# A change to a kernel

A Trainium2 kernel in Tile for eight cores. Each change is traced through the code before it is run; then its result is given, and at the end why.

## The inputs

From the reference program:

~~~python
kernel_name = 'mk_seq_postln_d1_jaxref_r4_942cfd'
~~~

The reference program's inputs, by name, type and shape, before any split over the cores:

~~~text
L0_attn_x: bfloat16 [4, 2048, 256]
L0_attn_sin: bfloat16 [1369, 16]
L0_attn_cos: bfloat16 [1369, 16]
L0_attn_w_qkv: bfloat16 [256, 768]
L0_attn_b_qkv: bfloat16 [768]
L0_attn_w_proj: bfloat16 [256, 256]
L0_attn_b_proj: bfloat16 [256]
L0_ffn_w_gate: bfloat16 [704, 256]
L0_ffn_w_up: bfloat16 [704, 256]
L0_ffn_w_down: bfloat16 [256, 704]
~~~

## The kernel

This version passes the check below. Lines that stand in the diff are not repeated here, as marked.

~~~python
import concourse.bass as bass
import concourse.tile as tile
from concourse import mybir
from concourse.masks import make_identity
F32 = mybir.dt.float32
BF16 = mybir.dt.bfloat16
I32 = mybir.dt.int32
ALU = mybir.AluOpType
ACTF = mybir.ActivationFunctionType
AX = mybir.AxisListType
N_TOK, C, H, DH = 2048, 256, 16, 16
N_ROPE = 1369
PREFIX = N_TOK - N_ROPE
OWN = N_TOK // 2
INTER = 704
GROUP = [list(range(8))]
ALL = ("core_a", "core_b", "hbm")
def input_shard_spec():
    return {
        "L0_attn_x": (("core_a", "core_b"), None, None),
        "L0_ffn_w_gate": (ALL, None),
        "L0_ffn_w_up": (ALL, None),
        "L0_ffn_w_down": (ALL, None),
    }
def kernel(tc, ins, outs):
    nc = tc.nc
    x = ins["L0_attn_x"]
    cos, sin = ins["L0_attn_cos"], ins["L0_attn_sin"]
    w_qkv, b_qkv = ins["L0_attn_w_qkv"], ins["L0_attn_b_qkv"]
    w_proj, b_proj = ins["L0_attn_w_proj"], ins["L0_attn_b_proj"]
    w_gate, w_up, w_down = ins["L0_ffn_w_gate"], ins["L0_ffn_w_up"], ins["L0_ffn_w_down"]
    out = outs[0]
    V, S, G, T, SY = nc.vector, nc.scalar, nc.gpsimd, nc.tensor, nc.sync
    from contextlib import ExitStack
    with ExitStack() as es:
        pool = lambda **k: es.enter_context(tc.tile_pool(**k))
        cst = pool(name="cst", bufs=1)
        dram = pool(name="dram", bufs=1, space=bass.MemoryType.DRAM)
        wk = pool(name="wk", bufs=2)
        pP = pool(name="pP", bufs=12)
        psS = es.enter_context(tc.psum_pool(name="psS", bufs=3))
        psO = es.enter_context(tc.psum_pool(name="psO", bufs=1))
# ... lines 43 to 223 stand in the diff
                    T.transpose(ps[:, (i * 2 + c) * 88 : (i * 2 + c + 1) * 88], gq[:, i, c * 128 : c * 128 + 128], ident[0:88, 0:88])
            for c in range(6):
                T.transpose(ps[:, 352 + c * 32 : 384 + c * 32], dq[:, c * 128 : c * 128 + 128], ident[0:32, 0:32])
# ... lines 227 to 245 stand in the diff
                for gi in range(2):
                    r = 32 * (2 * pr + gi)
                    kt = kt0 + k
                    T.matmul(
                        s[:, gi, k * Q : (k + 1) * Q],
# ... lines 251 to 285 stand in the diff
            V.reciprocal(rc[:], ps[:, :, :, 16])
            V.tensor_tensor(
# ... lines 288 to 311 stand in the diff
                    every_o[:].rearrange("p r t c -> p r (t c)"), obs[ci][:].rearrange("p t c -> p (t c)"),
# ... lines 313 to 409 stand in the diff
~~~

## The check

Each version is built for the chip and then run in the instruction-level simulator with its race detector on. The run must end, and the outputs must be finite and agree with the reference within bounds. A version can fail by a data race, a semaphore race, a deadlock, NaN or inf, wrong values, a read of memory that it has not written, or a refusal by the build. The simulator fills memory that was never written with NaN and refuses most reads of bytes that still belong to an earlier tile. Tile gives a tile its slot at its first write; tiles of one tag take their slots in the order in which the code first writes them, while other ready work may be reordered; a deadlock over slots is found when the kernel is built.

## Change 1, to the kernel above

~~~diff
--- before.py
+++ after.py
@@ -43,181 +43,182 @@
         psM = es.enter_context(tc.psum_pool(name="psM", bufs=1))
         pid = SY.partition_id()
         half = pid % 2
-        off_own = half * OWN
-        off_oth = (1 - half) * OWN
-        fill = cst.tile([97, 2, 112], BF16, name="fill")
-        V.memset(fill[:, 0], 1.0)
-        V.memset(fill[:, 1], 0.0)
-        cosP = dram.tile([N_TOK, DH], BF16, name="cosP")
-        sinP = dram.tile([N_TOK, DH], BF16, name="sinP")
-        for i, (tab, src) in enumerate(((cosP, cos), (sinP, sin))):
+        vpid = V.partition_id()
+        vhalf = vpid % 2
+        csn = cst.tile([128, 2, 16, DH], BF16, name="csn")
+        V.memset(csn[:, 0], 1.0)
+        V.memset(csn[:, 1], 0.0)
+        p0, j0 = PREFIX // 16, PREFIX % 16
+        for i, src in ((0, cos), (1, sin)):
             S.dma_start(
-                out=tab[0:PREFIX, :].flatten().rearrange("(p f) -> p f", p=97),
-                in_=fill[:, i],
+                out=csn[p0 + 1 : 128, i],
+                in_=src[16 - j0 : N_ROPE, :].rearrange("(p j) d -> p j d", j=16),
             )
-            S.dma_start(out=tab[PREFIX:N_TOK, :], in_=src[:, :])
+            S.dma_start(out=csn[p0 : p0 + 1, i, j0:16, :], in_=src[0 : 16 - j0, :].unsqueeze(0))
         xn = cst.tile([128, 16, C], BF16, name="xn")
-        for hf, off in ((0, off_own), (1, off_oth)):
-            for q in range(2):
-                SY.dma_start(
-                    out=xn[:, hf * 8 + q * 4 : hf * 8 + q * 4 + 4, :],
-                    in_=x[0, bass.ds(off, OWN), :].rearrange("(p j) c -> p j c", p=128)[
-                        :, q * 4 : q * 4 + 4, :
-                    ],
-                )
+        xv = x[0, :, :].rearrange("(p j) c -> p j c", j=16)
         wqkv = cst.tile([128, 2, 3 * C], BF16, name="wqkv")
-        S.dma_start(out=wqkv[:], in_=w_qkv[:, :].rearrange("(c p) n -> p c n", p=128))
+        wv_ = w_qkv[:, :].rearrange("(c p) n -> p c n", p=128)
+        for q in range(4):
+            hf = half if q < 2 else (1 - half)
+            SY.dma_start(
+                out=xn[:, q * 4 : q * 4 + 4, :],
+                in_=xv[:, bass.ds(hf * 8 + (q % 2) * 4, 4), :],
+            )
+            if q == 0:
+                S.dma_start(out=wqkv[:, :, 0 : 2 * C], in_=wv_[:, :, 0 : 2 * C])
         bqkv = cst.tile([1, 3 * C], BF16, name="bqkv")
         S.dma_start(out=bqkv[:], in_=b_qkv[:].unsqueeze(0))
-        csn = cst.tile([128, 2, 16, DH], BF16, name="csn")
-        for i, tab in ((0, cosP), (1, sinP)):
-            for hf, off in ((0, off_own), (1, off_oth)):
-                SY.dma_start(
-                    out=csn[:, i, hf * 8 : hf * 8 + 8, :],
-                    in_=tab[bass.ds(off, OWN), :].rearrange("(p j) d -> p j d", p=128),
-                )
+        S.dma_start(out=wqkv[:, :, 2 * C : 3 * C], in_=wv_[:, :, 2 * C : 3 * C])
         bv_bc = cst.tile([128, C], BF16, name="bv_bc")
-        G.dma_start(out=bv_bc[:], in_=b_qkv[2 * C : 3 * C].partition_broadcast(128))
+        SY.dma_start(out=bv_bc[:], in_=b_qkv[2 * C : 3 * C].partition_broadcast(128))
         bp_bc = cst.tile([128, C], BF16, name="bp_bc")
-        G.dma_start(out=bp_bc[:], in_=b_proj[:].partition_broadcast(128))
+        SY.dma_start(out=bp_bc[:], in_=b_proj[:].partition_broadcast(128))
         wp = cst.tile([128, 2, C], BF16, name="wp")
-        G.dma_start(out=wp[:], in_=w_proj[:, :].rearrange("(c p) n -> p c n", p=128))
+        SY.dma_start(out=wp[:], in_=w_proj[:, :].rearrange("(c p) n -> p c n", p=128))
         wgu = cst.tile([88, 2, C], BF16, name="wgu")
-        G.dma_start(out=wgu[:, 0, :], in_=w_gate[:, :])
-        G.dma_start(out=wgu[:, 1, :], in_=w_up[:, :])
+        SY.dma_start(out=wgu[:, 0, :], in_=w_gate[:, :])
+        SY.dma_start(out=wgu[:, 1, :], in_=w_up[:, :])
         wd = cst.tile([32, INTER], BF16, name="wd")
-        G.dma_start(out=wd[:], in_=w_down[:, :])
+        SY.dma_start(out=wd[:], in_=w_down[:, :])
+        es.enter_context(tc.manual_schedule(engines={
+            mybir.EngineType.PE, mybir.EngineType.Activation, mybir.EngineType.DVE, mybir.EngineType.Pool}))
+        ident = cst.tile([128, 128], BF16, name="ident")
+        make_identity(nc, ident[:])
         identf = cst.tile([128, 128], F32, name="identf")
-        make_identity(nc, identf[:])
-        ident = cst.tile([128, 128], BF16, name="ident")
-        V.tensor_copy(ident[:], identf[:])
         one1 = cst.tile([1, 1], BF16, name="one1")
-        V.memset(one1[:], 1.0)
+        G.memset(one1[:], 1.0)
+        warm = cst.tile([1, 1], F32, name="warm")
+        S.activation(warm[:], one1[:], ACTF.Exp)
         mhalf = cst.tile([128, 8], F32, name="mhalf")
-        G.memset(mhalf[:], -0.5)
-        dup = cst.tile([128, 4, 2, DH], BF16, name="dup")
-        dsum = cst.tile([128, 4, DH], BF16, name="dsum")
-        idv = ident[:].rearrange("p (g e d) -> p g e d", g=4, e=2)
-        V.tensor_tensor(out=dsum[:], in0=idv[:, :, 0, :], in1=idv[:, :, 1, :], op=ALU.add)
-        for e in range(2):
-            V.tensor_copy(dup[:, :, e, :], dsum[:])
-        wQK, bias_row = [], cst.tile([1, 2, H, 32], BF16, name="bias_row")
-        for i in range(2):
-            w = cst.tile([128, 2, H, 32], BF16, name=f"wqk{i}")
-            src = wqkv[:, :, i * C : (i + 1) * C].rearrange("p c (h d) -> p c h d", d=DH)
-            bsrc = bqkv[:, i * C : (i + 1) * C].rearrange("p (h d) -> p h d", d=DH)
-            for c in range(2):
-                V.tensor_copy(w[:, c, :, 0:16], src[:, c])
-                V.tensor_scalar(out=w[:, c, :, 16:24], in0=src[:, c, :, 8:16], scalar1=-1.0, scalar2=None, op0=ALU.mult)
-                V.tensor_copy(w[:, c, :, 24:32], src[:, c, :, 0:8])
-            G.tensor_copy(bias_row[:, i, :, 0:16], bsrc)
-            G.tensor_scalar(out=bias_row[:, i, :, 16:24], in0=bsrc[:, :, 8:16], scalar1=-1.0, scalar2=0.0, op0=ALU.mult, op1=ALU.add)
-            G.tensor_copy(bias_row[:, i, :, 24:32], bsrc[:, :, 0:8])
-            wQK.append(w)
-        bqk = cst.tile([128, 8], F32, name="bqk")
-        bps = psM.tile([128, 8], F32, name="bps", tag="M")
-        for i in range(2):
-            for hg in range(4):
-                T.matmul(
-                    bps[:, i * 4 + hg : i * 4 + hg + 1],
-                    lhsT=bias_row[:, i, hg * 4 : hg * 4 + 4, :].rearrange("p h e -> p (h e)"),
-                    rhs=one1[:], start=True, stop=True,
-                )
-        V.tensor_copy(bqk[:], bps[:])
         xT = [cst.tile([128, 2, 512], BF16, name=f"xT{i}") for i in range(4)]
         Tt = [cst.tile([128, 512], BF16, name=f"Tt{i}") for i in range(4)]
         KT = [[cst.tile([128, 512], BF16, name=f"KT{h}_{i}") for i in range(4)] for h in range(4)]
         QT = [[cst.tile([128, 512], BF16, name=f"QT{h}_{i}") for i in range(2)] for h in range(4)]
-        vA = [cst.tile([128, H, 32], BF16, name=f"vA{i}") for i in range(16)]
-        tn = cst.tile([128, 16, 4, 2, DH], BF16, name="tn")
-        for kt in range(16):
-            G.memset(vA[kt][:, :, 16:32], 0.0)
-            G.memset(vA[kt][:, :, 16:17], 1.0)
-        def ps_tile(early, shape, dt, name):
-            if early:
+        vA = [cst.tile([128, 4, H, 32], BF16, name=f"vA{i}") for i in range(4)]
+        tn = [cst.tile([128, 4, 4, 2, DH], BF16, name=f"tn{i}") for i in range(4)]
+        bx = cst.tile([128, 8, C], F32, name="bx")
+        bias_row = cst.tile([1, 2, H, 32], BF16, name="bias_row")
+        wQK = [cst.tile([128, 2, H, 32], BF16, name=f"wqk{i}") for i in range(2)]
+        bqk = cst.tile([128, 8], F32, name="bqk")
+        def spread(eng, dst, src):
+            eng.tensor_copy(dst[..., 0:16], src)
+            eng.tensor_scalar(out=dst[..., 16:24], in0=src[..., 8:16], scalar1=-1.0, scalar2=0.0, op0=ALU.mult, op1=ALU.add)
+            eng.tensor_copy(dst[..., 24:32], src[..., 0:8])
+        for i in range(2):
+            b_ = bqkv[:, i * C : (i + 1) * C].rearrange("p (h d) -> p h d", d=DH)
+            d_ = bias_row[:, i]
+            G.tensor_copy(d_[:, :, 0:16], b_)
+            G.tensor_scalar(out=d_[:, :, 16:24], in0=b_[:, :, 8:16], scalar1=-1.0, scalar2=0.0, op0=ALU.mult, op1=ALU.add)
+            G.tensor_copy(d_[:, :, 24:32], b_[:, :, 0:8])
+        G.tensor_copy(identf[:], ident[:])
+        G.memset(mhalf[:], -0.5)
+        for k in range(4):
+            G.memset(vA[k][:, :, :, 16:32], 0.0)
+            G.memset(vA[k][:, :, :, 16:17], 1.0)
+        def w_prep(i):
+            for c in range(2):
+                src = wqkv[:, c, i * C : (i + 1) * C].rearrange("p (h d) -> p h d", d=DH)
+                d_ = wQK[i][:, c]
+                V.tensor_copy(d_[:, :, 0:16], src)
+                V.tensor_scalar(out=d_[:, :, 16:24], in0=src[:, :, 8:16], scalar1=-1.0, scalar2=None, op0=ALU.mult)
+                V.tensor_copy(d_[:, :, 24:32], src[:, :, 0:8])
+        dup = cst.tile([128, 4, 2, DH], BF16, name="dup")
+        idv = ident[:].rearrange("p (g e d) -> p g e d", g=4, e=2)
+        for e in range(2):
+            V.tensor_tensor(out=dup[:, :, e, :], in0=idv[:, :, 0, :], in1=idv[:, :, 1, :], op=ALU.add)
+        def psum(slot, shape, dt, name):
+            if slot == "S":
                 return psS.tile(shape, dt, name=name, tag="S")
             return psM.tile(shape, dt, name=name, tag="M")
-        def do_xT(pc):
-            ps = ps_tile(True, [128, 2, 4, 128], BF16, "xps")
+        def tn_build(pc):
+            hf = vhalf if pc < 2 else (1 - vhalf)
+            for i in range(2):
+                V.tensor_copy(
+                    tn[pc][:, :, :, i, :],
+                    csn[:, i, bass.ds(hf * 8 + (pc % 2) * 4, 4), :].unsqueeze(2).to_broadcast([128, 4, 4, DH]),
+                )
+        def do_T(pc, eng, slot="S"):
+            ps = psum(slot, [128, 4, 128], BF16, "tps")
+            for j in range(4):
+                T.transpose(ps[:, j, :], tn[pc][:, j].rearrange("p g i d -> p (g i d)"), ident[:])
+            f = S.copy if eng == "S" else V.tensor_copy
+            f(Tt[pc][:], ps[:].rearrange("p j t -> p (j t)"))
+        def do_xT(pc, eng, slot="S"):
+            ps = psum(slot, [128, 2, 4, 128], BF16, "xps")
             for j in range(4):
                 for c in range(2):
                     T.transpose(ps[:, c, j, :], xn[:, pc * 4 + j, c * 128 : c * 128 + 128], ident[:])
-            V.tensor_copy(xT[pc][:], ps[:].rearrange("p c j t -> p c (j t)"))
-        def do_T(pc):
-            for i in range(2):
-                V.tensor_copy(
-                    tn[:, pc * 4 : pc * 4 + 4, :, i, :],
-                    csn[:, i, pc * 4 : pc * 4 + 4, :].unsqueeze(2).to_broadcast([128, 4, 4, DH]),
-                )
-            ps = ps_tile(True, [128, 4, 128], BF16, "tps")
-            for j in range(4):
-                T.transpose(ps[:, j, :], tn[:, pc * 4 + j].rearrange("p g i d -> p (g i d)"), ident[:])
-            S.copy(Tt[pc][:], ps[:].rearrange("p j t -> p (j t)"))
-        def qk_mm(i, hg, pc, early):
-            ps = ps_tile(early, [128, 512], F32, "qkps")
+            f = S.copy if eng == "S" else V.tensor_copy
+            f(xT[pc][:], ps[:].rearrange("p c j t -> p c (j t)"))
+        def qk_mm(i, hg, pc, slot):
+            ps = psum(slot, [128, 512], F32, "qkps")
             for c in range(2):
                 T.matmul(
                     ps[:], lhsT=wQK[i][:, c, hg * 4 : hg * 4 + 4, :].rearrange("p h e -> p (h e)"),
                     rhs=xT[pc][:, c, :], start=(c == 0), stop=(c == 1),
                 )
             return ps
-        def do_Q(hg, pc, early=False):
-            ps = qk_mm(0, hg, pc, early)
+        def do_K(hg, pc, slot="M"):
+            ps = qk_mm(1, hg, pc, slot)
             V.scalar_tensor_tensor(
-                out=QT[hg][pc][:], in0=ps[:], scalar=bqk[:, hg : hg + 1], in1=Tt[pc][:], op0=ALU.add, op1=ALU.mult
+                out=KT[hg][pc][:], in0=ps[:], scalar=bqk[:, 4 + hg : 5 + hg], in1=Tt[pc][:], op0=ALU.add, op1=ALU.mult
             )
-        def do_K(hg, pc, early=False):
-            ps = qk_mm(1, hg, pc, early)
-            kk = wk.tile([128, 512], BF16, name="kk", tag="kk")
+        def gen_Q(hg, pc, slot="M", eng="V"):
+            ps = qk_mm(0, hg, pc, slot)
+            qq = wk.tile([128, 512], BF16, name="qq", tag="qq")
             V.scalar_tensor_tensor(
-                out=kk[:], in0=ps[:], scalar=bqk[:, 4 + hg : 5 + hg], in1=Tt[pc][:], op0=ALU.add, op1=ALU.mult
+                out=qq[:], in0=ps[:], scalar=bqk[:, hg : hg + 1], in1=Tt[pc][:], op0=ALU.add, op1=ALU.mult
             )
-            ps2 = ps_tile(early, [128, 512], F32, "kdps")
-            T.matmul(ps2[:], lhsT=dup[:].rearrange("p g e d -> p (g e d)"), rhs=kk[:], start=True, stop=True)
-            if early:
-                S.copy(KT[hg][pc][:], ps2[:])
-            else:
-                V.tensor_copy(KT[hg][pc][:], ps2[:])
-        def do_V(kt, early=False):
-            ps = ps_tile(early, [128, C], F32, "vps")
-            for c in range(2):
-                T.matmul(
-                    ps[:], lhsT=xT[kt // 4][:, c, (kt % 4) * 128 : (kt % 4) * 128 + 128],
-                    rhs=wqkv[:, c, 2 * C : 3 * C], start=(c == 0), stop=(c == 1),
-                )
+            yield
+            ps2 = psum(slot, [128, 512], F32, "qdps")
+            T.matmul(ps2[:], lhsT=dup[:].rearrange("p g e d -> p (g e d)"), rhs=qq[:], start=True, stop=True)
+            (S.copy if eng == "S" else V.tensor_copy)(QT[hg][pc][:], ps2[:])
+            yield
+        def do_V4(pc, slot="S"):
+            ps = psum(slot, [128, 4, C], F32, "vps")
+            for j in range(4):
+                for c in range(2):
+                    T.matmul(
+                        ps[:, j], lhsT=xT[pc][:, c, j * 128 : j * 128 + 128],
+                        rhs=wqkv[:, c, 2 * C : 3 * C], start=(c == 0), stop=(c == 1),
+                    )
             V.tensor_tensor(
-                out=vA[kt][:, :, 0:16], in0=ps[:].rearrange("p (h d) -> p h d", d=DH),
-                in1=bv_bc[:].rearrange("p (h d) -> p h d", d=DH), op=ALU.add,
+                out=vA[pc][:, :, :, 0:16], in0=ps[:].rearrange("p j (h d) -> p j h d", d=DH),
+                in1=bv_bc[:].rearrange("p (h d) -> p h d", d=DH).unsqueeze(1).to_broadcast([128, 4, H, DH]), op=ALU.add,
             )
-        def quant(src, dst, P, nb, tg, half_scale=False):
-            n = nb * 16
+        def gen_quant(src, dst, P, nb, tg, half_scale=False):
             am = wk.tile([P, nb], F32, name="am" + tg, tag="am" + tg)
             sc = wk.tile([P, nb], F32, name="sc" + tg, tag="sc" + tg)
             rc = wk.tile([P, nb], F32, name="rc" + tg, tag="rc" + tg)
             v = wk.tile([P, nb, 16], F32, name="v" + tg, tag="v" + tg)
             m = wk.tile([P, nb, 16], F32, name="m" + tg, tag="m" + tg)
+            bc = lambda t: t[:].unsqueeze(2).to_broadcast([P, nb, 16])
             V.tensor_reduce(out=am[:], in_=src, axis=AX.X, op=ALU.max, apply_absolute_value=True)
             V.tensor_scalar(out=sc[:], in0=am[:], scalar1=(1.0 / 6.0) * (1 + 4e-7), scalar2=1e-12, op0=ALU.mult, op1=ALU.max)
             V.reciprocal(rc[:], sc[:])
-            bc = lambda t: t[:].unsqueeze(2).to_broadcast([P, nb, 16])
+            yield
             V.tensor_tensor(out=v[:], in0=src, in1=bc(rc), op=ALU.mult)
             V.tensor_scalar(out=m[:].bitcast(I32), in0=v[:].bitcast(I32), scalar1=0x7F800000, scalar2=None, op0=ALU.bitwise_and)
+            yield
             V.tensor_scalar(out=m[:], in0=m[:], scalar1=1.0, scalar2=1.5 * 2.0**22, op0=ALU.max, op1=ALU.mult)
             V.tensor_tensor(out=v[:], in0=v[:], in1=m[:], op=ALU.add)
+            yield
             V.tensor_tensor(out=v[:], in0=v[:], in1=m[:], op=ALU.subtract)
             if half_scale:
                 V.tensor_scalar(out=sc[:], in0=sc[:], scalar1=0.5, scalar2=None, op0=ALU.mult)
             V.tensor_tensor(out=dst, in0=v[:], in1=bc(sc), op=ALU.mult)
+            yield
+        blk = lambda ap: ap.rearrange("p (b e) -> p b e", e=16)
         mine = cst.tile([128, 544], BF16, name="mine")
         every = cst.tile([128, 8, 544], BF16, name="every")
-        def do_weights():
+        def gen_weights():
             gq = cst.tile([88, 2, C], BF16, name="gq")
             dq = cst.tile([32, 768], BF16, name="dq")
             V.memset(dq[:, INTER:768], 0.0)
             for i in range(2):
-                quant(wgu[:, i, :].rearrange("p (b e) -> p b e", e=16), gq[:, i, :].rearrange("p (b e) -> p b e", e=16),
-                      88, 16, "w", half_scale=(i == 1))
-            quant(wd[:].rearrange("p (b e) -> p b e", e=16), dq[:, 0:INTER].rearrange("p (b e) -> p b e", e=16), 32, 44, "h")
+                yield from gen_quant(blk(wgu[:, i, :]), blk(gq[:, i, :]), 88, 16, "w", half_scale=(i == 1))
+            yield from gen_quant(blk(wd[:]), blk(dq[:, 0:INTER]), 32, 44, "h")
             ps = psM.tile([128, 544], BF16, name="wps", tag="M")
             for i in range(2):
                 for c in range(2):
@@ -227,19 +228,23 @@
             V.tensor_copy(mine[:], ps[:])
             with tc.collective(replica_groups=GROUP, shared_outs=[every[:]], sems=1) as cc:
                 (recv,) = cc.sems
-                inc = cc.remote_dma_broadcast_einops(every[:], mine[:], remote_sem=recv, repeat="R p f -> S p R f")
+                cc.remote_dma_broadcast_einops(every[:], mine[:], remote_sem=recv, repeat="R p f -> S p R f")
                 cc.wait_inc(recv, 16, acquire=[every[:]])
-        bx = cst.tile([128, 8, C], F32, name="bx")
-        chunks = [(0, 512), (512, 256), (768, 128), (896, 128)]
+            yield
+        CH = [(0, 256), (256, 256), (512, 256), (768, 128), (896, 128)]
         steps = []
-        for ci, (q0, Q) in enumerate(chunks):
+        for ci, (q0, Q) in enumerate(CH):
+            KS = 512 // Q
             for hg in range(4):
-                KS = 512 // Q
                 for ktg in range(16 // KS):
                     for pr in range(2):
                         steps.append((ci, q0, Q, hg, ktg * KS, KS, pr))
-        def emit_S(st):
-            ci, q0, Q, hg, kt0, KS, pr = st
+        NP = len(steps) // 2
+        sts, Ps, ops, onat = {}, {}, {}, {}
+        def emit_S(i):
+            if i >= len(steps):
+                return
+            ci, q0, Q, hg, kt0, KS, pr = steps[i]
             s = psS.tile([128, 2, 512], F32, name="sT", tag="S")
             qc = q0 % 512
             for k in range(KS):
@@ -251,35 +256,38 @@
                         lhsT=KT[hg][kt // 4][r : r + 32, (kt % 4) * 128 : (kt % 4) * 128 + 128],
                         rhs=QT[hg][q0 // 512][r : r + 32, qc : qc + Q], start=True, stop=True,
                     )
-            return s
-        def emit_E(s):
+            sts[i] = s
+        def emit_E(i):
             p = pP.tile([128, 2, 512], BF16, name="pT", tag="P")
-            S.activation(p[:], s[:], ACTF.Exp, scale=0.25)
-            return p
-        ops = {}
-        onat = {}
-        def emit_PV(st, p):
-            ci, q0, Q, hg, kt0, KS, pr = st
-            if kt0 == 0 and pr == 0:
+            S.activation(p[:], sts.pop(i)[:], ACTF.Exp, scale=0.25)
+            Ps[i] = p
+        def emit_PV(g):
+            ci, q0, Q, hg, kt0, KS, _ = steps[2 * g]
+            if kt0 == 0:
                 ops[ci, hg] = psO.tile([128, Q], F32, name="oT", tag="O")
             o = ops[ci, hg]
             for k in range(KS):
-                for gi in range(2):
-                    g = 2 * pr + gi
-                    kt = kt0 + k
-                    T.matmul(
-                        o[32 * g : 32 * g + 32, :], lhsT=vA[kt][:, hg * 4 + g, :],
-                        rhs=p[:, gi, k * Q : (k + 1) * Q], start=(kt == 0), stop=(kt == 15),
-                    )
-            if kt0 + KS == 16 and pr == 1:
-                finish_hg(ci, q0, Q, hg, o)
-        def finish_hg(ci, q0, Q, hg, o):
+                for pr in range(2):
+                    p = Ps[2 * g + pr]
+                    for gi in range(2):
+                        h4 = 2 * pr + gi
+                        kt = kt0 + k
+                        T.matmul(
+                            o[32 * h4 : 32 * h4 + 32, :], lhsT=vA[kt // 4][:, kt % 4, hg * 4 + h4, :],
+                            rhs=p[:, gi, k * Q : (k + 1) * Q], start=(kt == 0), stop=(kt == 15),
+                        )
+            del Ps[2 * g], Ps[2 * g + 1]
+            return kt0 + KS == 16
+        def gen_finish_hg(ci, hg, slot="M"):
+            q0, Q = CH[ci]
             nt = Q // 128
+            o = ops.pop((ci, hg))
             if hg == 0:
                 onat[ci] = wk.tile([128, nt, C], BF16, name="onat", tag="onat")
             osb = wk.tile([128, Q], F32, name="osb", tag="osb")
             V.tensor_copy(osb[:], o[:])
-            ps = psM.tile([128, nt, 4, 32], F32, name="onps", tag="M")
+            yield
+            ps = psum(slot, [128, nt, 4, 32], F32, "onps")
             for t in range(nt):
                 T.transpose(ps[:, t].rearrange("p g e -> p (g e)"), osb[:, t * 128 : t * 128 + 128], identf[:])
             rc = wk.tile([128, nt, 4], F32, name="rcl", tag="rcl")
@@ -288,24 +296,82 @@
                 out=onat[ci][:, :, hg * 64 : hg * 64 + 64].rearrange("p t (g d) -> p t g d", d=DH),
                 in0=ps[:, :, :, 0:16], in1=rc[:].unsqueeze(3).to_broadcast([128, nt, 4, DH]), op=ALU.mult,
             )
-            if hg == 3:
-                finish_chunk(ci, q0, Q)
-        def rstd_of(src, tg):
-            st6 = wk.tile([128, 6], F32, name="st6" + tg, tag="st6" + tg)
-            mv = wk.tile([128, 2], F32, name="mv" + tg, tag="mv" + tg)
-            rs = wk.tile([128, 1], F32, name="rs" + tg, tag="rs" + tg)
-            V.bn_stats(st6[:], src)
-            V.bn_aggr(mv[:], st6[:])
-            V.tensor_scalar(out=rs[:], in0=mv[:, 1:2], scalar1=1e-5, scalar2=None, op0=ALU.add)
-            G.tensor_tensor(out=rs[:], in0=rs[:], in1=mhalf[:, 0:1], op=ALU.pow)
-            return mv, rs
+            yield
         obs = {}
-        def finish_chunk(ci, q0, Q):
-            nt = Q // 128
+        def gen_ln(src, dst, nt, tg):
+            st6 = wk.tile([128, nt, 6], F32, name="st6" + tg, tag="st6" + tg)
+            mv = wk.tile([128, nt, 2], F32, name="mv" + tg, tag="mv" + tg)
+            rs = wk.tile([128, nt], F32, name="rs" + tg, tag="rs" + tg)
+            for t in range(nt):
+                V.bn_stats(st6[:, t], src[:, t])
+                V.bn_aggr(mv[:, t], st6[:, t])
+            V.tensor_scalar(out=rs[:], in0=mv[:, :, 1], scalar1=1e-5, scalar2=None, op0=ALU.add)
+            G.tensor_tensor(out=rs[:], in0=rs[:], in1=mhalf[:, 0:nt], op=ALU.pow)
+            yield
+            for t in range(nt):
+                V.tensor_scalar(
+                    out=dst[:, t], in0=src[:, t], scalar1=mv[:, t, 0:1], scalar2=rs[:, t : t + 1], op0=ALU.subtract, op1=ALU.mult
+                )
+        def gen_ffn(ci, slot="M"):
+            q0, Q = CH[ci]
+            nt, j = Q // 128, q0 // 128
+            on = onat.pop(ci)
+            ps = psum(slot, [128, nt, 2, 128], BF16, "otps")
+            for t in range(nt):
+                for c in range(2):
+                    T.transpose(ps[:, t, c, :], on[:, t, c * 128 : c * 128 + 128], ident[:])
+            oTb = wk.tile([128, nt, 2, 128], BF16, name="oTb", tag="oTb")
+            V.tensor_copy(oTb[:], ps[:])
+            yield
+            yp = psum(slot, [128, nt, C], F32, "yp")
+            for t in range(nt):
+                for c in range(2):
+                    T.matmul(yp[:, t], lhsT=oTb[:, t, c, :], rhs=wp[:, c, :], start=(c == 0), stop=(c == 1))
+            y = wk.tile([128, nt, C], F32, name="y", tag="y")
+            V.tensor_tensor(out=y[:], in0=yp[:], in1=bx[:, j : j + nt, :], op=ALU.add)
+            x1 = wk.tile([128, nt, C], F32, name="x1", tag="x1")
+            yield from gen_ln(y, x1, nt, "a")
+            yield
+            xq = wk.tile([128, nt, C], BF16, name="xq", tag="xq")
+            f_ = lambda a: a[:].rearrange("p t (b e) -> p (t b) e", e=16)
+            yield from gen_quant(f_(x1), f_(xq), 128, nt * 16, "x")
+            ps = psum(slot, [128, nt, 2, 128], BF16, "xqps")
+            for t in range(nt):
+                for c in range(2):
+                    T.transpose(ps[:, t, c, :], xq[:, t, c * 128 : c * 128 + 128], ident[:])
+            xqT = wk.tile([128, nt, 2, 128], BF16, name="xqT", tag="xqT")
+            V.tensor_copy(xqT[:], ps[:])
+            yield
             obs[ci] = wk.tile([128, nt, C], BF16, name="ob", tag="ob")
-            for t in range(nt):
-                ffn_tile(ci, q0 // 128 + t, t)
-            every_o = cst.tile([128, 8, nt, C], BF16, name=f"every_o", tag="every_o")
+            hs = [wk.tile([128, INTER], F32, name="h", tag="h") for _ in range(nt)]
+            prev = None
+            for t in range(nt):
+                h = hs[t]
+                for s in range(4):
+                    gu = psum(slot, [128, 2, 2, 88], F32, "gu")
+                    for i in range(2):
+                        for c in range(2):
+                            o = (i * 2 + c) * 88
+                            T.matmul(
+                                gu[:, i], lhsT=xqT[:, t, c, :], rhs=every[:, 2 * s : 2 * s + 2, o : o + 88],
+                                start=(c == 0), stop=(c == 1),
+                            )
+                    th = wk.tile([128, 2, 88], F32, name="th", tag="th")
+                    if prev is not None:
+                        next(prev, None)
+                    yield lambda: S.activation(th[:], gu[:, 0], ACTF.Tanh, scale=0.5)
+                    V.scalar_tensor_tensor(out=th[:], in0=th[:], scalar=1.0, in1=gu[:, 0], op0=ALU.add, op1=ALU.mult)
+                    V.tensor_tensor(
+                        out=h[:, s * 176 : s * 176 + 176].rearrange("p (r n) -> p r n", r=2), in0=th[:], in1=gu[:, 1], op=ALU.mult
+                    )
+                    yield
+                if prev is not None:
+                    for _ in prev:
+                        yield
+                prev = gen_down(ci, t, h, x1, slot)
+            for _ in prev:
+                yield
+            every_o = cst.tile([128, 8, nt, C], BF16, name="every_o", tag="every_o")
             with tc.collective(replica_groups=GROUP, shared_outs=[every_o[:]], sems=1) as cc:
                 (recv,) = cc.sems
                 cc.remote_dma_broadcast_einops(
@@ -313,97 +379,141 @@
                     remote_sem=recv, repeat="R p f -> S p R f",
                 )
                 cc.wait_inc(recv, 16, acquire=[every_o[:]])
-            dst = out[:, :, :].rearrange("b (h p j) c -> p (b h) j c", h=2, p=128)
-            j0 = q0 // 128
+            dst = out[:, :, :].rearrange("b (p h j) c -> p b h j c", h=2, p=128)
             for r in range(8):
-                SY.dma_start(out=dst[:, r, j0 : j0 + nt, :], in_=every_o[:, r])
-        def ffn_tile(ci, j, t):
-            ps = psM.tile([128, 2, 128], BF16, name="otps", tag="M")
-            for c in range(2):
-                T.transpose(ps[:, c, :], onat[ci][:, t, c * 128 : c * 128 + 128], ident[:])
-            oTb = wk.tile([128, 2, 128], BF16, name="oTb", tag="oTb")
-            V.tensor_copy(oTb[:], ps[:])
-            yp = psM.tile([128, C], F32, name="yp", tag="M")
-            for c in range(2):
-                T.matmul(yp[:], lhsT=oTb[:, c, :], rhs=wp[:, c, :], start=(c == 0), stop=(c == 1))
-            y = wk.tile([128, C], F32, name="y", tag="y")
-            V.tensor_tensor(out=y[:], in0=yp[:], in1=bx[:, j, :], op=ALU.add)
-            mv, rs = rstd_of(y[:], "a")
-            x1 = wk.tile([128, C], F32, name="x1", tag="x1")
-            V.tensor_scalar(out=x1[:], in0=y[:], scalar1=mv[:, 0:1], scalar2=rs[:, 0:1], op0=ALU.subtract, op1=ALU.mult)
-            xq = wk.tile([128, C], BF16, name="xq", tag="xq")
-            quant(x1[:].rearrange("p (b e) -> p b e", e=16), xq[:].rearrange("p (b e) -> p b e", e=16), 128, 16, "x")
-            ps = psM.tile([128, 2, 128], BF16, name="xqps", tag="M")
-            for c in range(2):
-                T.transpose(ps[:, c, :], xq[:, c * 128 : c * 128 + 128], ident[:])
-            xqT = wk.tile([128, 2, 128], BF16, name="xqT", tag="xqT")
-            V.tensor_copy(xqT[:], ps[:])
-            h = wk.tile([128, INTER], F32, name="h", tag="h")
-            for s in range(4):
-                gu = psM.tile([128, 2, 2, 88], F32, name="gu", tag="M")
-                for i in range(2):
-                    for c in range(2):
-                        o = (i * 2 + c) * 88
-                        T.matmul(
-                            gu[:, i], lhsT=xqT[:, c, :], rhs=every[:, 2 * s : 2 * s + 2, o : o + 88],
-                            start=(c == 0), stop=(c == 1),
-                        )
-                th = wk.tile([128, 2, 88], F32, name="th", tag="th")
-                S.activation(th[:], gu[:, 0], ACTF.Tanh, scale=0.5)
-                V.scalar_tensor_tensor(out=th[:], in0=th[:], scalar=1.0, in1=gu[:, 0], op0=ALU.add, op1=ALU.mult)
-                V.tensor_tensor(
-                    out=h[:, s * 176 : s * 176 + 176].rearrange("p (r n) -> p r n", r=2), in0=th[:], in1=gu[:, 1], op=ALU.mult
-                )
+                SY.dma_start(out=dst[:, r // 2, r % 2, j : j + nt, :], in_=every_o[:, r])
+        def gen_down(ci, t, h, x1, slot):
             hq = wk.tile([128, 768], BF16, name="hq", tag="hq")
             V.memset(hq[:, INTER:768], 0.0)
-            quant(h[:].rearrange("p (b e) -> p b e", e=16), hq[:, 0:INTER].rearrange("p (b e) -> p b e", e=16), 128, 44, "h")
-            ps = psM.tile([128, 6, 128], BF16, name="hqps", tag="M")
+            yield from gen_quant(blk(h[:]), blk(hq[:, 0:INTER]), 128, 44, "h")
+            ps = psum(slot, [128, 6, 128], BF16, "hqps")
             for c in range(6):
                 T.transpose(ps[:, c, :], hq[:, c * 128 : c * 128 + 128], ident[:])
             hqT = wk.tile([128, 6, 128], BF16, name="hqT", tag="hqT")
             V.tensor_copy(hqT[:], ps[:])
-            y2 = psM.tile([128, C], F32, name="y2", tag="M")
+            yield
+            y2 = psum(slot, [128, C], F32, "y2")
             for c in range(6):
                 T.matmul(
                     y2[:].rearrange("p (r n) -> p r n", r=8), lhsT=hqT[:, c, :], rhs=every[:, :, 352 + c * 32 : 384 + c * 32],
                     start=(c == 0), stop=(c == 5),
                 )
-            z = wk.tile([128, C], F32, name="z", tag="z")
-            V.tensor_tensor(out=z[:], in0=y2[:], in1=x1[:], op=ALU.add)
-            mv, rs = rstd_of(z[:], "b")
-            V.tensor_scalar(out=obs[ci][:, t, :], in0=z[:], scalar1=mv[:, 0:1], scalar2=rs[:, 0:1], op0=ALU.subtract, op1=ALU.mult)
+            z = wk.tile([128, 1, C], F32, name="z", tag="z")
+            V.tensor_tensor(out=z[:, 0], in0=y2[:], in1=x1[:, t], op=ALU.add)
+            yield from gen_ln(z, obs[ci][:, t : t + 1], 1, "b")
+            yield
+        def run(g):
+            for fn in g:
+                if fn is not None:
+                    fn()
+        tn_build(0)
+        w_prep(1)
+        w_prep(0)
+        do_T(0, "S")
+        do_xT(0, "V")
+        bps = psM.tile([128, 8], F32, name="bps", tag="M")
+        for i in range(2):
+            for hg in range(4):
+                T.matmul(
+                    bps[:, i * 4 + hg : i * 4 + hg + 1],
+                    lhsT=bias_row[:, i, hg * 4 : hg * 4 + 4, :].rearrange("p h e -> p (h e)"),
+                    rhs=one1[:], start=True, stop=True,
+                )
+        V.tensor_copy(bqk[:], bps[:])
+        gq0 = gen_Q(0, 0, "S", "S")
+        next(gq0)
+        do_K(0, 0, "S")
+        run(gq0)
+        emit_S(0)
+        emit_S(1)
+        for pc in range(1, 4):
+            tn_build(pc)
+        for pc in range(1, 4):
+            do_T(pc, "V", "M")
+            do_xT(pc, "V", "M")
+            do_K(0, pc, "M")
+            if pc == 1:
+                emit_S(2)
+        from collections import deque
+        early = deque()
         for pc in range(4):
-            do_xT(pc)
-            do_T(pc)
-            if pc < 2:
-                do_Q(0, pc, True)
-            do_K(0, pc, True)
-        bg = []
-        for kt in range(16):
-            bg.append(lambda kt=kt: do_V(kt))
-        bg.append(lambda: [
-            G.tensor_tensor(out=bx[:, j, :], in0=xn[:, j, :], in1=bp_bc[:], op=ALU.add) for j in range(8)
-        ])
-        bg2 = []
+            early.append(lambda pc=pc: do_V4(pc))
+        def gen_K(hg):
+            for pc in range(4):
+                do_K(hg, pc)
+                yield
+        def gen_misc():
+            for j in range(8):
+                G.tensor_tensor(out=bx[:, j, :], in0=xn[:, j, :], in1=bp_bc[:], op=ALU.add)
+            yield
+        bg = deque()
         for hg in range(1, 4):
-            for pc in range(4):
-                bg2.append(lambda hg=hg, pc=pc: do_K(hg, pc))
-                if pc < 2:
-                    bg2.append(lambda hg=hg, pc=pc: do_Q(hg, pc))
-        LOOK = 3
-        sts, Ps = {}, {}
-        for i in range(LOOK):
-            sts[i] = emit_S(steps[i])
-        for i, st in enumerate(steps):
-            Ps[i] = emit_E(sts.pop(i))
-            if i + LOOK < len(steps):
-                sts[i + LOOK] = emit_S(steps[i + LOOK])
-            if bg:
-                bg.pop(0)()
-                if i % 2 == 0 and bg:
-                    bg.pop(0)()
-            elif bg2 and i % 3 == 0:
-                bg2.pop(0)()
-            if i == 40:
-                do_weights()
-            emit_PV(st, Ps.pop(i))
+            bg.append(gen_K(hg))
+            bg.append(gen_Q(hg, 0))
+        bg.append(gen_misc())
+        bg.append(gen_weights())
+        for hg in range(4):
+            bg.append(gen_Q(hg, 1))
+        pri = deque()
+        deferred = []
+        pend = None
+        LAG = 4
+        pv_next = 0
+        for g in range(NP):
+            emit_E(2 * g)
+            for fn in deferred:
+                fn()
+            deferred = []
+            emit_E(2 * g + 1)
+            emit_S(2 * g + 3)
+            emit_S(2 * g + 4)
+            lag = LAG if g < NP - 12 else max(1, LAG - (g - (NP - 12)) // 3)
+            while pv_next <= g - lag:
+                if emit_PV(pv_next):
+                    ci, _, _, hg, _, _, _ = steps[2 * pv_next]
+                    pri.append(gen_finish_hg(ci, hg))
+                    if hg == 3 and ci < len(CH) - 1:
+                        bg.append(("ffn", ci))
+                pv_next += 1
+            if pend is not None:
+                next(pend)
+                pend = None
+            if early and g % 2 == 0:
+                early.popleft()()
+            if pri:
+                try:
+                    next(pri[0])
+                except StopIteration:
+                    pri.popleft()
+            nq = 1 if g >= 8 else 1
+            while nq > 0 and bg:
+                if isinstance(bg[0], tuple):
+                    if pri:
+                        break
+                    bg[0] = gen_ffn(bg[0][1])
+                try:
+                    fn = next(bg[0])
+                    nq -= 1
+                    if fn is not None:
+                        deferred.append(fn)
+                        pend = bg[0]
+                except StopIteration:
+                    bg.popleft()
+        for fn in deferred:
+            fn()
+        if pend is not None:
+            next(pend)
+        while bg:
+            if isinstance(bg[0], tuple):
+                while pri:
+                    run(pri.popleft())
+                bg[0] = gen_ffn(bg[0][1])
+            run(bg.popleft())
+        while pv_next < NP:
+            if emit_PV(pv_next):
+                ci, _, _, hg, _, _, _ = steps[2 * pv_next]
+                pri.append(gen_finish_hg(ci, hg, "S"))
+            pv_next += 1
+        while pri:
+            run(pri.popleft())
+        run(gen_ffn(len(CH) - 1, "S"))
~~~

### Trace

Step 1. The hunks, in order.
- Tables: `cosP`, `sinP` and `fill` go. `csn` is memset on V, then partly overwritten by ACT DMAs. `xn` is loaded with token = 16p + j. The weight loads that were on GpSimd move to SP. `vpid` is new.
- `manual_schedule` fixes the order on PE, ACT, DVE and Pool. `ident` is made directly in BF16, `vA` and `tn` are regrouped by four, and the duplication moves from K to Q.
- `gen_*` generators replace straight functions. PSUM tags stay S (3 slots of 2 banks), O and M (1 bank each).
- Chunks become 256, 256, 256, 128, 128. PV lags by 4 pairs, with `pP` at 12 slots.
- The FFN is batched over nt tiles, tanh is deferred, the output mapping becomes `(p h j)`, and there is a new driver loop.

Step 2. Does `csn` hold every token? PREFIX is 679, so p0 = 42 and j0 = 7. `src[9:1369]` has 1360 rows, which is 85 x 16, and fills partitions 43..127. `src[0:9]` fills partition 42, j 7..15. The rest keeps cos 1 and sin 0. The memset and the DMAs overlap, so Tile orders them as tracked writes.

Step 3. Is the token order consistent? `xv[:, bass.ds(hf * 8 + (q % 2) * 4, 4), :]` puts the own half in j 0..7 of `xn`, and the dynamic start reaches at most 12 of 16. `tn_build` uses the same expression with `vhalf`. Its DVE operand has a register offset along the free dimension only, and dim 0 stays the partition. Output token 16p + 8h + j matches `"b (p h j) c -> p b h j c"`, with r = 2b + h as before. K and V share the other-half order. The order agrees.

Step 4. Is duplicating Q instead of K the same score? `dup` is ident summed over e, copied to both e, so it gives q_cos + q_sin in both halves. Its product with (k_cos, k_sin) over 32 rows is the rotated dot product. The algebra is symmetric; only the rounding site moves.

Step 5. PSUM sizes. `vps` is 4 x 256 x 4 = 4096 bytes, two banks of an S slot, and each j group stays inside one bank. `yp` with nt = 2 is 2048 bytes, `onps` 1024, `gu` 1408, `hqps` 1536, `xps` 2048. All M tiles fit one bank. Banks: 6 + 1 + 1 = 8.

Step 6. Accumulation groups. In `emit_PV` the four h4 groups stay open together in one bank, but on four different quadrants. The Trainium skill's PSUM page clears written-bits per bank and quadrant, so each `start=(kt == 0)` touches only its own group. In `vps`, `yp` and `gu` each column group closes before the next starts, and a start clears bits, not data.

Step 7. S slots with `do_V4`. Before the loop sT 0, 1, 2 are live. At g=0, E(0) and E(1) run, and S(3) and S(4) take their slots. `do_V4(0)` then finds 2, 3, 4 live, so its PE write waits for E(2), which the code emits later. Does E(2) need anything behind V4? It needs S(2), earlier on PE, and a P slot, free at that point. ACT holds nothing before it that waits for V4, so V4 proceeds. At g=6 V4(3) waits for E(14), whose P slot comes from pair 1, and PV(1) was emitted at g=5. No cycle.

Step 8. P slots: pair g reuses the slots of pair g-6, whose PV is emitted at g-2. With lag 4 at most five pairs, ten tiles, are live.

Step 9. Are producers emitted before readers? `gen_K(1)` takes g=0..3 and `gen_Q(1,0)` g=4 and 5. Step 16, the first of hg 1, is emitted at g=6 by `emit_S(2 * g + 4)`, before that trip's bg step: just in time. hg 2 is ready at g=11 and needed at 14; hg 3 at g=17 and needed at 22. `QT[*][1]` is written by about g=39 and first read at step 128, g=62. PV(0) at g=4 uses `vA[0]` from g=0; PV(6) at g=10 uses `vA[3]` from g=6. `bx` and `every` precede ffn 0, which follows them in `bg`.

Step 10. The single M slot. Does any M tile stay live while another is first written ahead of its readers? `qkps`, `qdps`, `onps`, `yp` and `y2` are all read before the next yield. `gu` is the exception: it is yielded with tanh deferred. On the next trip `deferred` runs, then `next(pend)` emits both DVE reads before `pri` and `bg` can allocate M. That leaves `next(prev, None)`, called between the `gu` matmuls and the lambda. If it reached `hqps`, the DVE copy to `hqT` would stand before the reads that free `gu`, a cycle.

Step 11. Counting closes that. `gen_quant` has four yields, and s runs 0..3, so exactly four calls end at its last yield. `hqps` is reached only in `for _ in prev`, after the fourth `gu` has been read. For nt = 1, `prev` is None during the s loop.

Step 12. The O slot as the lag shrinks. At g=119, PV(115) ends hg 0 and PV(116) starts hg 1 before the `osb` copy is emitted. The copy is on DVE and needs PV(115) only; the DVE work before it is fed by earlier PE and ACT work. `pri` was emptied at g=117, so this finish is at its head. The same holds at g=122 (119, 120) and g=125 (123, 124). The blocked PV on PE waits for the DVE copy, and that copy waits for no PE work at or behind it.

Step 13. The tail. After the loop `pend` is finished, remaining FFNs run with the lambda called in place, then PV(127) and `gen_finish_hg(ci, hg, "S")`. `onat` has two slots; `onat[2]` is first written near g=75, and `onat[0]` was read near g=40. Tags `h`, `x1` and `ob` have two slots, and at most two are live inside one FFN.

Step 14. SBUF. `cst` is about 112 KB, `pP` 24.6 KB, `wk` about 64 KB, together some 200 KB against about 208 KiB. It fits with over 10 KB spare.

Step 15. Operands. GpSimd touches SBUF only (`identf`, `bias_row`, `bx`, pow). Each DVE op has one PSUM tensor at most. PSUM narrow writes are PE transposes only, in even unit-step runs. `every_o` keeps its one slot and the same collective pattern; each core sends before it waits, in one program order. The insides of `manual_schedule`, the collective and `partition_id` on V are not printed.

Step 16. Weighing. No fault is met. The riskiest new access is `hqps` in the one M slot beside a live `gu`; the four yields of `gen_quant` against `for s in range(4)` close it. Next is `QT[1][0]`, ready one trip before its first read. The remaining doubt lies in unseen builder parts. The forecast is a pass.

Verdict before the run: it passes the check (chance of passing: 77 in 100).

### Result

The version passed the check.

## Why change 1 passed

A near version deadlocked:

~~~text
concourse.bass_interp.DeadlockException: Deadlock detected!
Tile onps_1843 (needed by I-1844, InstMatmult from kernel.py::292) is waiting for a slot of tag 'M' of pool 'psM' (bufs=1); all of that tag's slots are held by gu_1813.
If the tiles on a line above must be live at the same time, raise bufs= for their tag or give some of them another tag.
Core 0, ins I-1845, InstMatmult from kernel.py::292 deadlocked waiting for instruction I-1844, InstMatmult from kernel.py::292 to start in instruction I-1845
Core 0, ins I-1847, InstReciprocal from kernel.py::294 deadlocked waiting for instruction I-1844, InstMatmult from kernel.py::292 to complete in instruction I-1847
[cut]
~~~

From that version to this one:

~~~diff
--- before.py
+++ after.py
@@ -365,4 +365,5 @@
                         out=h[:, s * 176 : s * 176 + 176].rearrange("p (r n) -> p r n", r=2), in0=th[:], in1=gu[:, 1], op=ALU.mult
                     )
+                    yield
                 if prev is not None:
                     for _ in prev:
@@ -456,4 +457,5 @@
         pri = deque()
         deferred = []
+        pend = None
         LAG = 4
         pv_next = 0
@@ -474,4 +476,7 @@
                         bg.append(("ffn", ci))
                 pv_next += 1
+            if pend is not None:
+                next(pend)
+                pend = None
             if early and g % 2 == 0:
                 early.popleft()()
@@ -492,8 +497,11 @@
                     if fn is not None:
                         deferred.append(fn)
+                        pend = bg[0]
                 except StopIteration:
                     bg.popleft()
         for fn in deferred:
             fn()
+        if pend is not None:
+            next(pend)
         while bg:
             if isinstance(bg[0], tuple):
~~~

The tightest place is the one slot of tag `M`. A `gu` tile stays live across the lambda yield: its tanh goes into `deferred`, and its last two readers are the DVE instructions after that yield. PE and DVE follow code order under `tc.manual_schedule`. So those two readers must be emitted before anything else first writes an `M` tile and puts its own DVE reader ahead of them.

The code keeps this right. `deferred` runs after `emit_E(2 * g)`. Then `next(pend)` emits the `scalar_tensor_tensor` and `tensor_tensor` and stops at the added `yield`. Only afterwards come `next(pri[0])` and the `bg` loop.

The near version lacks that `yield` and the `pend` lines, so the DVE reads come only when `bg` is stepped, after `next(pri[0])`. A `gen_finish_hg` at its second step then writes `onps` first. The message says so: `onps_1843` waits for tag 'M', held by `gu_1813`, and reciprocal I-1847 waits for matmult I-1844. In the near version's code order the `gu` reads stand behind that reciprocal on DVE, which closes the cycle; the printed part of the message does not list them. The rule that a tile gets its slot at its first write is the one given under "The check". That DVE cannot pass a blocked instruction agrees with the Trainium skill's PSUM page, which has VectorE's queue strictly first in, first out and matmuls in program order.

On a chip. No chip run of this version is shown, and a pass in the simulator leaves that open.

The trace in hindsight. The forecast was right. Step 10 decided it: "`next(pend)` emits both DVE reads before `pri` and `bg` can allocate M" is the protection that the near version lacks. Step 16 ranks `hqps` as the riskiest instead; steps 10 and 11 close that too, since `gen_quant` yields four times against four calls. Recounted: `QT[1][0]` is done at g=5 and step 16 is emitted at g=6; the lag shrinks at g=119, 122 and 125; SBUF comes to about 200 KB. Step 15 left the insides of `manual_schedule`, the collective and `partition_id` unseen; the pass settles these for the build, the simulator and the detector only.

To carry over. When a change spreads work over generators with fixed engine order and a one-slot PSUM tag, check at each yield that the live tile's last readers are emitted before any other generator can first write a tile of that tag.
